# A change to a kernel

A Trainium2 kernel in raw Bass. Each change is traced through the code before it is run; then its result is given, and at the end why.

## The inputs

From the reference program:

~~~python
kernel_name = 'mk_gnn_preln_d1_gnn_r32_3dbe6e'
~~~

The reference program's inputs, by name, type and shape:

~~~text
x: float32 [625, 768]
src: int32 [20000]
dst: int32 [20000]
L0_gnn_W1s: float32 [768, 768]
L0_gnn_b1s: float32 [768]
L0_gnn_W1d: float32 [768, 768]
L0_gnn_b1d: float32 [768]
L0_gnn_attn1: float32 [8, 96]
L0_gnn_ln1_w: float32 [768]
L0_gnn_ln1_b: float32 [768]
L0_gnn_Wos: float32 [768, 768]
L0_gnn_bos: float32 [768]
L0_gnn_Wod: float32 [768, 768]
L0_gnn_bod: float32 [768]
L0_gnn_attno: float32 [1, 768]
L0_gnn_lno_w: float32 [768]
L0_gnn_lno_b: float32 [768]
~~~

## The kernel

This version passes the check below. Parts that the changes do not touch are left out, as marked.

~~~python
import concourse.bass as bass
from concourse import mybir
from contextlib import ExitStack
def gnn_kernel(nc, x, src, dst, W1s, b1s, W1d, b1d, attn1, ln1_w, ln1_b,
               Wos, bos, Wod, bod, attno, lno_w, lno_b, out):
    f32, bf16, i32 = mybir.dt.float32, mybir.dt.bfloat16, mybir.dt.int32
    ALU, ACT, AX = mybir.AluOpType, mybir.ActivationFunctionType, mybir.AxisListType
    ds = bass.ds
    P = 128
    N, D = x.shape
    E = src.shape[0]
    NC = -(-N // P)
    NLAST = N - (NC - 1) * P
    KC = D // P
    H1 = attn1.shape[0]
    G = 4
    QT = -(-((E + (G - 1) * N) // G) // P)
    ROW = D + 8
    HALF = ROW // 2
    EP = 125
    ET = E // EP
    assert EP * ET == E and N <= NC * P and QT * P * G >= E
    LO = 32
    HI = NC * P // LO
    NEG = -1.0e30
    EPS = 1e-5
    RING = 3
    LOOPS = QT // RING
    SIX = 2 * RING
    ITEMS = QT + NC - 1
    src_sorted = nc.dram_tensor("src_sorted", [E + ET, 1], i32).ap()
    src_win = nc.dram_tensor("src_win", [E + 1, G], i32).ap()
    fs_table = [nc.dram_tensor(f"fs_table{l}", [NC * P, ROW], f32).ap() for l in range(2)]
    fd_table = [nc.dram_tensor(f"fd_table{l}", [NC * P, ROW], f32).ap() for l in range(2)]
    h_saved = nc.dram_tensor("h_saved", [P, NC * D], f32).ap()
    ctx = ExitStack()
    with ctx:
        def sb(name, shape, dt=f32):
            return ctx.enter_context(nc.sbuf_tensor(name, shape, dt))
        def sem(name):
            return ctx.enter_context(nc.semaphore(name))
        vres = sb("vres", [P, QT, ROW])
        gring = sb("gring", [P, RING, G, ROW])
        fring = sb("fring", [P, RING, ROW])
# ... lines 45 to 48 left out
        srcq = sb("srcq", [P, QT, G], i32)
        dstrow = sb("dstrow", [P, QT], i32)
        dstq = sb("dstq", [P, QT])
        ident = sb("ident", [P, P])
        slotidx = sb("slotidx", [P, RING, G + 1], i32)
# ... lines 54 to 66 left out
        ps = ctx.enter_context(nc.psum_tensor("ps", [P, 8, 512], f32))
# ... lines 68 to 73 left out
            def __init__(self, flat):
                self.flat, self.at = flat, 0
# ... lines 76 to 92 left out
        xt = cv([NC, D])
# ... lines 94 to 100 left out
        lnw, lnb = lnwb[:, 0:D], lnwb[:, D:2 * D]
        stats = cv([NC, 12])
        mv = cv([NC, 2])
        rstd = cv([NC])
        shift = cv([NC])
# ... lines 106 to 111 left out
        oh_hi = cv([ET, HI], bf16)
# ... lines 113 to 120 left out
        digitf = ch([2, ET])
# ... lines 122 to 141 left out
        first = cz([2, NC])
# ... lines 143 to 157 left out
        iota_lo = cz([P])
# ... lines 159 to 172 left out
            v["sm"] = cg([QT, 2])
            v["back"] = cg([2, H])
            v["w"] = cg([QT, H])
            v["iota"] = cg([P])
            v["hot"] = cg([RING, P])
            v["zrow"] = cg([512], bf16)
            return v
        wts = gflat[:, 0:2 * KC * D].rearrange("p (m k n) -> p m k n", m=2, k=KC)
        edges_in = sem("edges_in")
        x_in = sem("x_in")
        pad_ready = sem("pad_ready")
        params_in = [sem(f"params_in{l}") for l in range(2)]
        attn_in = sem("attn_in")
        ln_in = sem("ln_in")
        weights_in = [[sem(f"weights_in{l}_{m}") for m in range(2)] for l in range(2)]
        consts_ready = sem("consts_ready")
        pool_step = sem("pool_step")
        dve_step = sem("dve_step")
        act_step = sem("act_step")
        digits_ready = sem("digits_ready")
# ... lines 193 to 210 left out
        var_ready = sem("var_ready")
        sd_ready = sem("sd_ready")
        h_ready = [sem(f"h_ready{l}") for l in range(2)]
        norm_ready = sem("norm_ready")
# ... lines 215 to 218 left out
        proj_read = sem("proj_read")
        tbl_ready = sem("tbl_ready")
        tbl_stored = [sem(f"tbl_stored{k}") for k in range(4)]
        prep_done = sem("prep_done")
        idx_ready = [sem(f"idx_ready{l}") for l in range(2)]
        rows_in_a = [[sem(f"rows_in_a{l}_{r}") for r in range(RING)] for l in range(2)]
        rows_in_b = [[sem(f"rows_in_b{l}_{r}") for r in range(RING)] for l in range(2)]
# ... lines 226 to 231 left out
        sum_mm = [sem(f"sum_mm{l}") for l in range(2)]
# ... lines 233 to 240 left out
        w_mm = sem("w_mm")
        w_ready = sem("w_ready")
        wT_ready = sem("wT_ready")
        comb_const = sem("comb_const")
        hot_ready = [sem(f"hot_ready{l}") for l in range(2)]
        item_mm = [sem(f"item_mm{l}") for l in range(2)]
        mean_ready = sem("mean_ready")
        elu_exp = sem("elu_exp")
        kept_in = sem("kept_in")
        y_ready = sem("y_ready")
        y_stored = sem("y_stored")
        heads = (H1, 1)
        ACT_EDGES = (G - 1, G)
        PER = (12, 10)
        params = ((W1s, b1s, W1d, b1d, attn1, ln1_w, ln1_b), (Wos, bos, Wod, bod, attno, lno_w, lno_b))
        class Link:
            def __init__(self, eng, s):
                self.eng, self.s, self.n = eng, s, 0
            def __call__(self, ins):
                self.need(self.note(ins))
            def note(self, ins):
                self.n += 1
                ins.then_inc(self.s, 1)
                return self.n
            def need(self, count):
                self.eng.wait_ge(self.s, count)
        def bc(ap, axis, n):
            v = ap.unsqueeze(axis)
            shape = list(v.shape)
            shape[axis] = n
            return v.to_broadcast(shape)
        def stored_target(l, k):
            per_layer = len([n for n in range(2 * NC) if n % 4 == k])
            return 16 * per_layer * (l + 1)
        def kept(c):
            return fflat[:, c * D:(c + 1) * D] if c < RING else zflat[:, (c - RING) * D:(c - RING + 1) * D]
        def gmx(l):
            return gmax[:, :, :] if l == 0 else gmax[:, :, :].rearrange("p t h -> p (t h)")[:, 0:QT].unsqueeze(2)
        block = ctx.enter_context(nc.Block())
        @block.sync
        def _(sp):
            sp.dma_start(dst_e[0:EP, :], dst.rearrange("(p t) -> p t", t=ET)).then_inc(edges_in, 16)
            sp.wait_ge(consts_ready, 1)
            sp.dma_start(dst_n[0:EP - 1, :], dst[1:1 + (EP - 1) * ET].rearrange("(p t) -> p t", t=ET))\
                .then_inc(edges_in, 16)
            sp.dma_start(dst_n[EP - 1:EP, 0:ET - 1], dst[1 + (EP - 1) * ET:E].rearrange("(a t) -> a t", a=1))\
                .then_inc(edges_in, 16)
            sp.dma_start(src_e[0:EP, :], src.rearrange("(p t) -> p t", t=ET)).then_inc(edges_in, 16)
            sp.dma_start(xt[:, 0:NC - 1, :], x[0:(NC - 1) * P, :].rearrange("(c p) d -> p c d", p=P))\
                .then_inc(x_in, 16)
            sp.wait_ge(pad_ready, 1)
            sp.dma_start(xt[0:NLAST, NC - 1, :], x[(NC - 1) * P:N, :]).then_inc(x_in, 16)
            def load_biases(l):
                for to, of in ((bias[:, 0, :], params[l][1]), (bias[:, 1, :], params[l][3])):
                    sp.dma_start(to, of.partition_broadcast(P)).then_inc(params_in[l], 16)
            def load_attention(l):
                sp.dma_start(a08[:, :], params[l][4].rearrange("h d -> (h d)").partition_broadcast(P))\
                    .then_inc(attn_in, 16)
            def load_weights(l, which=(0, 1)):
                for m in which:
                    sp.dma_start(wts[:, m, :, :], params[l][2 * m].rearrange("(k p) n -> p k n", p=P))\
                        .then_inc(weights_in[l][m], 16)
            load_weights(0, (0,))
            load_biases(0)
            load_attention(0)
            load_weights(0, (1,))
            sp.wait_ge(edges_in, 64)
            sp.dma_start(src_sorted[0:E, :].rearrange("(p t) a -> p (t a)", t=ET), src_e[0:EP, :])\
                .then_inc(src_copied, 16)
            sp.dma_start(src_sorted[E:E + ET, :].rearrange("(a t) o -> a (t o)", a=1), srcwin[0:1, 0:ET])\
                .then_inc(src_copied, 16)
            sp.wait_ge(order_known, 1)
            sp.dma_start(srcwin[0:EP, 0:ET], src_sorted[0:E, :].rearrange("(p t) a -> p (t a)", t=ET))\
# ... lines 314 to 323 left out
            for l in range(2):
                for n in range(2 * NC):
                    c, m = n // 2, n % 2
                    to = (fs_table, fd_table)[m][l]
                    sp.wait_ge(tbl_ready, 2 * NC * l + n + 1)
                    sp.dma_start(to[c * P:(c + 1) * P, :], tbl[:, n % 4, :]).then_inc(tbl_stored[n % 4], 16)
                sp.wait_ge(dlt_ready[l], QT)
                if l == 0:
                    load_attention(1)
                    sp.wait_ge(h_stored, 16)
                    sp.dma_start(fflat[:, 0:RING * D], h_saved[:, 0:RING * D]).then_inc(kept_in, 16)
                    sp.dma_start(zflat[:, 0:(NC - RING) * D], h_saved[:, RING * D:NC * D]).then_inc(kept_in, 16)
                else:
                    sp.dma_start(fflat[:, 0:RING * D].rearrange("p (c d) -> p c d", c=RING),
                                 x[0:RING * P, :].rearrange("(c p) d -> p c d", p=P)).then_inc(kept_in, 16)
                    for c in range(RING, NC):
                        k = P if c < NC - 1 else NLAST
                        sp.dma_start(kept(c)[0:k, :], x[c * P:c * P + k, :]).then_inc(kept_in, 16)
                sp.wait_ge(item_mm[l], ITEMS)
                sp.dma_start(lnw, params[l][5].partition_broadcast(P)).then_inc(ln_in, 16)
                sp.dma_start(lnb, params[l][6].partition_broadcast(P)).then_inc(ln_in, 16)
                if l == 0:
                    load_weights(1)
                    load_biases(1)
            for c in range(NC):
                k = P if c < NC - 1 else NLAST
                sp.wait_ge(y_ready, c + 1)
                sp.dma_start(out[c * P:c * P + k, :], xt[0:k, c, :]).then_inc(y_stored, 16)
            sp.wait_ge(y_stored, 16 * NC)
        @block.gpsimd
        def _(po):
            step = Link(po, pool_step)
            def take_wait(k=0):
                return nc.gpsimd.tensor_tensor(turn[:, k + 1:k + 2], turn[:, 0:1], turn[:, 0:1], ALU.add)
            step(nc.gpsimd.memset(turn[:, :], 0))
            step(nc.gpsimd.memset(dst_n[96:P, :], 1 << 20))
            nc.gpsimd.memset(srcwin[:, :], 0).then_inc(consts_ready, 1)
            step(nc.gpsimd.memset(ident[:, :], 0.0))
            step(nc.gpsimd.affine_select(out=ident[:, :], in_=ident[:, :], compare_op=ALU.not_equal, fill=1.0,
# ... lines 363 to 375 left out
            step(nc.gpsimd.iota(qidx, pattern=[[P, QT]], base=0, channel_multiplier=1,
                                allow_small_or_imprecise_dtypes=True))
            nc.gpsimd.memset(zeroQ, 0.0).then_inc(consts_ready, 1)
            po.wait_ge(src_copied, 32)
            po.wait_ge(flag_ready, 1)
            not_sorted = po.value_load(flag[0:1, 0:1])
            with po.If(not_sorted > 0):
                with po.Fori(0, ET) as i:
                    po.wait_ge(pos_ready, i + 1)
                    take_wait().then_inc(turn_done, 1)
                    po.indirect_dma_start(src_sorted, bass.IndirectOffsetOnAxis(ap=pos_i[0:EP, :], axis=0),
                                          src_c[0:EP, :], None).then_inc(scattered, 16)
                    po.wait_ge(turn_done, i + 1)
                po.wait_ge(scattered, 16 * ET)
                po.sem_inc(order_known, 1)
            with po.Else():
                po.sem_inc(order_known, 1)
            po.wait_ge(win_stored, 32)
            po.wait_ge(e0_ready, 1)
            for t in range(QT):
                po.indirect_dma_start(srcq[:, t, :], None, src_win,
                                      bass.IndirectOffsetOnAxis(ap=e0i[:, t:t + 1], axis=0)).then_inc(srcq_in, 16)
            po.wait_ge(srcq_in, 16 * QT)
            def gathers(l, t, u, trip, first):
                if first:
                    for k in range(4):
                        po.wait_ge(tbl_stored[k], stored_target(l, k))
                nc.gpsimd.tensor_copy(slotidx[:, u, 0:G],
                                      srcq[:, ds(t, 1), :].rearrange("p a g -> p (a g)"))\
                    .then_inc(idx_ready[l], 1)
                nc.gpsimd.tensor_copy(slotidx[:, u, G:G + 1], dstrow[:, ds(t, 1)]).then_inc(idx_ready[l], 1)
                po.wait_ge(idx_ready[l], t * 2 + 2)
                if not first:
                    po.wait_ge(sum_mm[l], (t - RING) * G + 2)
                take_wait()
                po.indirect_dma_start(fring[:, u, :], None, fd_table[l],
                                      bass.IndirectOffsetOnAxis(ap=slotidx[:, u, G:G + 1], axis=0))\
                    .then_inc(rows_in_a[l][u], 16)
                for j in range(G):
                    if j == 2 and not first:
                        po.wait_ge(sum_mm[l], (t - RING + 1) * G)
                        take_wait(1)
                    po.indirect_dma_start(gring[:, u, j, :], None, fs_table[l],
                                          bass.IndirectOffsetOnAxis(ap=slotidx[:, u, j:j + 1], axis=0))\
                        .then_inc((rows_in_a, rows_in_b)[j // 2][l][u], 16)
            def linear(l, t, u, trip):
                H = heads[l]
                po.wait_ge(rows_in_a[l][u], (trip + 1) * 48)
                po.wait_ge(rows_in_b[l][u], (trip + 1) * 32)
                nc.gpsimd.tensor_tensor(lin[:, u, :, 0:H], gring[:, u, :, D:D + H],
                                        bc(fring[:, u, D:D + H], 1, G), ALU.add).then_inc(lin_step[l], 1)
                po.wait_ge(lin_step[l], t + 1)
                po.wait_ge(prep_done, 1)
                mk = mask[:, ds(t, 1), :].rearrange("p a g -> p (a g)")
                nc.gpsimd.tensor_tensor(lin[:, u, :, 0:H], lin[:, u, :, 0:H],
                                        bc(mk, 2, H), ALU.add).then_inc(lin_ready[l], 1)
            def weigh3(t, u):
                po.wait_ge(exp_done[0], t + 1)
                row = gring[:, u, G - 1, 0:D].rearrange("p (h d) -> p h d", h=H1)
                nc.gpsimd.tensor_tensor(row, row, bc(gring[:, u, G - 1, D:D + H1], 2, D // H1), ALU.mult)\
                    .then_inc(prod3_ready, 1)
            for l in range(2):
                gathers(l, 0, 0, 0, True)
                gathers(l, 1, 1, 0, True)
                linear(l, 0, 0, 0)
                gathers(l, 2, 2, 0, True)
                if l == 0:
                    weigh3(0, 0)
                linear(l, 1, 1, 0)
                with po.Fori(1, LOOPS) as i:
                    for u in range(RING):
                        gathers(l, i * RING + u, u, i, False)
                        if l == 0:
                            weigh3(i * RING + (u - 2), (u - 2) % RING)
                        prev = (u - 1) % RING
                        linear(l, i * RING + (u - 1), prev, i if u else i - 1)
                for t in range(LOOPS * RING, QT):
                    gathers(l, t, t % RING, t // RING, False)
                    if l == 0:
                        weigh3(t - 2, (t - 2) % RING)
                    linear(l, t - 1, (t - 1) % RING, (t - 1) // RING)
                linear(l, QT - 1, (QT - 1) % RING, (QT - 1) // RING)
                if l == 0:
                    weigh3(QT - 2, (QT - 2) % RING)
                    weigh3(QT - 1, (QT - 1) % RING)
                cb = combine_views(heads[l])
                po.wait_ge(sum_mm[l], (QT - 1) * G)
                nc.gpsimd.memset(cb["zrow"][0:1, :], 0.0).then_inc(comb_const, 1)
                nc.gpsimd.iota(cb["iota"], pattern=[[1, P]], base=0, channel_multiplier=0,
                               allow_small_or_imprecise_dtypes=True).then_inc(comb_const, 1)
        @block.scalar
        def _(act):
            step = Link(act, act_step)
            def sqrt_var(n, of):
                act.wait_ge(var_ready, n)
                nc.scalar.activation(of, of, ACT.Sqrt).then_inc(sd_ready, 1)
            def copy_hT(l, c):
                act.wait_ge(hT_mm, NC * l + c + 1)
                b = 2 * (c % 2)
                nc.scalar.activation(hT[:, :, c * P:(c + 1) * P],
                                     psf[:, b * 512:b * 512 + D].rearrange("p (k n) -> p k n", k=KC),
                                     ACT.Copy).then_inc(hT_ready, 1)
            def weigh(l, t, u):
                H = heads[l]
                act.wait_ge(dlt_ready[l], t + 1)
                if l == 0:
                    nc.scalar.activation(gring[:, u, :, D:D + H], dlt[:, u, :, 0:H], ACT.Exp).then_inc(exp_done[l], 1)
                    act.wait_ge(exp_done[l], t + 1)
                    for j in range(ACT_EDGES[l]):
                        for h in range(H):
# ... lines 486 to 489 left out
                else:
                    nc.scalar.activation(dlt[:, u, :, 0:1], dlt[:, u, :, 0:1], ACT.Exp).then_inc(exp_done[l], 1)
                    act.wait_ge(exp_done[l], t + 1)
                    for j in range(G):
                        nc.scalar.activation(gring[:, u, j, :], gring[:, u, j, :], ACT.Copy,
                                             scale=dlt[:, u, j, 0:1]).then_inc(prod_ready[l], 1)
            def save(l, t, u):
                act.wait_ge(sum_mm[l], (t + 1) * G)
                b = 2 * u
                row = vres[:, ds(t, 1), :].rearrange("p a n -> p (a n)")
                nc.scalar.activation(row[:, 0:HALF], ps[:, b, 0:HALF], ACT.Copy)
                nc.scalar.activation(row[:, HALF:ROW], ps[:, b + 1, 0:HALF], ACT.Copy).then_inc(sum_saved[l], 1)
            sqrt_var(1, rstd)
            act.wait_ge(norm_ready, 1)
            for c in range(NC):
                nc.scalar.activation(ht[:, c, :], xt[:, c, :], ACT.Relu, bias=shift[:, c:c + 1],
                                     scale=rstd[:, c:c + 1]).then_inc(h_ready[0], 1)
            for c in range(NC):
                copy_hT(0, c)
            for l in range(2):
                for k in range(4):
                    act.wait_ge(tbl_stored[k], stored_target(l, k))
                weigh(l, 0, 0)
                for t in range(1, RING):
                    weigh(l, t, t)
                    save(l, t - 1, t - 1)
                with act.Fori(1, LOOPS) as i:
# ... lines 517 to 522 left out
                save(l, QT - 1, (QT - 1) % RING)
                cb = combine_views(heads[l])
                act.wait_ge(w_arg, l + 1)
                nc.scalar.activation(cb["mT"][0:QT, :, :], cb["mT"][0:QT, :, :], ACT.Exp).then_inc(wT_ready, 1)
                for c in range(NC):
                    act.wait_ge(mean_ready, NC * l + c + 1)
                    step(nc.scalar.activation(expneg[:, c, :], xt[:, c, :], ACT.Relu, scale=-1.0))
                    nc.scalar.activation(expneg[:, c, :], expneg[:, c, :], ACT.Exp, scale=-1.0).then_inc(elu_exp, 1)
                for c in range(NC):
                    sqrt_var(NC * l + c + 2, rstd[:, c:c + 1])
                    if l == 0 and c:
                        copy_hT(1, c - 1)
                if l == 0:
                    copy_hT(1, NC - 1)
        @block.vector
        def _(ve):
            step = Link(ve, dve_step)
            tt, ts = nc.vector.tensor_tensor, nc.vector.tensor_scalar
            def pick(to, of, less):
                part = picked[:, :]
                step(nc.vector.memset(to[:, :], 0.0))
                for c in range(NC):
                    step(ts(part, chunkof[:, c:c + QT], float(c), None, ALU.is_equal))
                    if less:
                        step(nc.vector.scalar_tensor_tensor(part, of, -less * c, part, ALU.add, ALU.mult))
                    else:
                        step(tt(part, of, part, ALU.mult))
                    step(tt(to[:, c:c + QT], to[:, c:c + QT], part, ALU.add))
            def var_of(c):
                for k in range(2):
                    got = step.note(nc.vector.bn_stats(stats[:, c, 6 * k:6 * k + 6],
                                                       xt[:, c, k * (D // 2):(k + 1) * (D // 2)]))
                return got
            nc.vector.memset(xt[96:P, NC - 1, :], 0.0).then_inc(pad_ready, 1)
            step(nc.vector.memset(zero8, 0.0))
            def table_consts(l):
                ve.wait_ge(attn_in, 16 * (l + 1))
                step(ts(a02, a08[:, :], 0.2, None, ALU.mult))
                step(ts(a08[:, :], a08[:, :], 0.8, None, ALU.mult))
                for k in range(4):
                    step(nc.vector.memset(tbl[:, k, D:ROW], 1.0))
            def table(l, n):
                H = heads[l]
                m, k = n % 2, n % 4
                ve.wait_ge(params_in[l], 32)
                if n >= 4:
                    ve.wait_ge(tbl_stored[k], stored_target(l, k) - 16 * (len(range(n, 2 * NC, 4))))
                ve.wait_ge(proj_mm, 2 * NC * l + n + 1)
                b = 4 + 2 * (n % 2)
                for hf in range(2):
                    last = tt(tbl[:, k, hf * (D // 2):(hf + 1) * (D // 2)], ps[:, b + hf, 0:D // 2],
                              bias[:, m, hf * (D // 2):(hf + 1) * (D // 2)], ALU.add)
                    if hf == 0:
                        step.note(last)
                last.then_inc(proj_read, 1)
                ve.wait_ge(proj_read, 2 * NC * l + n + 1)
                step(tt(tmp, tbl[:, k, 0:D], a02, ALU.mult))
                nc.vector.reduce_sum(tbl[:, k, D:D + H], tmp.rearrange("p (h d) -> p h d", h=H),
                                     axis=AX.X).then_inc(tbl_ready, 1)
                ve.wait_ge(tbl_ready, 2 * NC * l + n + 1)
            ve.wait_ge(edges_in, 64)
            ve.wait_ge(consts_ready, 2)
            step(tt(unsorted_e[0:EP, :], dst_e[0:EP, :], dst_n[0:EP, :], ALU.is_gt))
            step(nc.vector.reduce_sum(nodecnt[0:EP, :], unsorted_e[0:EP, :], axis=AX.X))
            step(ts(digit[0:EP, 0, :], dst_e[0:EP, :], LO - 1, None, ALU.bitwise_and))
            step(ts(digit[0:EP, 1, :], dst_e[0:EP, :], LO.bit_length() - 1, None, ALU.logical_shift_right))
            step(nc.vector.tensor_copy(digitf[0:EP, :, :], digit[0:EP, :, :]))
            tt(oh_lo[0:EP, :, :], bc(iota_lo[0:EP, 0:LO], 1, ET), bc(digitf[0:EP, 0, :], 2, LO),
               ALU.is_equal).then_inc(digits_ready, 1)
            ve.wait_ge(x_in, 32)
            for c in range(NC):
                step.need(var_of(c))
                step(nc.vector.bn_aggr(mv[:, c, :], stats[:, c, :]))
            ts(rstd.unsqueeze(2), mv[:, :, 1:2], EPS, None, ALU.add).then_inc(var_ready, 1)
            ve.wait_ge(sd_ready, 1)
            step(nc.vector.reciprocal(rstd, rstd))
            nc.vector.scalar_tensor_tensor(shift, mv[:, :, 0], -1.0, rstd, ALU.mult, ALU.mult).then_inc(norm_ready, 1)
            tt(oh_hi[0:EP, :, :], bc(iota_lo[0:EP, 0:HI], 1, ET), bc(digitf[0:EP, 1, :], 2, HI),
               ALU.is_equal).then_inc(digits_ready, 1)
            table_consts(0)
            table(0, 0)
            ve.wait_ge(hist_done, 1)
            nc.vector.tensor_copy(flag[0:1, :], ps[0:1, 1, 0:1]).then_inc(flag_ready, 1)
            nc.vector.tensor_copy(cnt32[0:LO, :], ps[0:LO, 0, 0:HI]).then_inc(prep_in, 1)
            ve.wait_ge(hist_done, 2)
            step(nc.vector.tensor_copy(cnt[:, 0, :], ps[:, 2, 0:NC]))
            step(ts(cnt_i, cnt[:, 0, :], float(G - 1), None, ALU.add))
            step(ts(cnt_i, cnt_i, G.bit_length() - 1, None, ALU.logical_shift_right))
# ... lines 611 to 623 left out
            with ve.If(not_sorted > 0):
                for c in range(NC):
                    ts(rank[:, c, :], ident[:, :], first[:, 0, c:c + 1], None, ALU.mult).then_inc(base_in, 1)
                ve.wait_ge(base_mm, 1)
                nc.vector.tensor_copy(base.rearrange("p a b -> p (a b)"), psf[:, 0:NC * P])\
                    .then_inc(base_in, 1)
                with ve.Fori(0, ET) as i:
# ... lines 631 to 633 left out
                    tt(jd, oh_lo[0:EP, ds(i, 1), :].to_broadcast([EP, HI, LO]),
                       bc(oh_hi[0:EP, ds(i, 1), :].rearrange("p a c -> p (a c)"), 2, LO), ALU.mult).then_inc(joint_ready, 1)
                    ve.wait_ge(joint_mm, i + 1)
                    flat = lambda v: v[0:EP, :, :].rearrange("p a b -> p (a b)")
                    tt(flat(rank), psf[0:EP, 0:NC * P], flat(base), ALU.add).then_inc(base_in, 1)
                    ve.wait_ge(base_in, NC + 2 + i * 7)
                    tt(flat(rank), flat(rank), flat(joint), ALU.mult).then_inc(base_in, 1)
                    ve.wait_ge(base_in, NC + 3 + i * 7)
                    nc.vector.reduce_sum(pos_f[0:EP, :], flat(rank), axis=AX.X).then_inc(base_in, 1)
                    ve.wait_ge(base_in, NC + 4 + i * 7)
                    nc.vector.tensor_copy(pos_i[0:EP, :], pos_f[0:EP, :]).then_inc(base_in, 1)
# ... lines 645 to 664 left out
            step(tt(wB[:, :, 2, :], ohB[:, 0:NC, :], bc(cnt[:, 1, :], 2, QT), ALU.mult))
            tt(wB2, ohB[:, NC:2 * NC, :], bc(cnt[:, 0, :], 2, QT), ALU.mult).then_inc(prep_in, 1)
            ve.wait_ge(win_in, 32)
            for j in range(G):
# ... lines 669 to 684 left out
            step(tt(left, q[:, 3, :], e0, ALU.subtract))
            ts(e0i, e0, float(E), None, ALU.min).then_inc(e0_ready, 1)
            table(0, 1)
            step(tt(mask[:, :, :], bc(iota4, 1, QT), bc(left, 2, G), ALU.is_ge))
# ... lines 689 to 701 left out
            def logits(l, t, u, trip, first=False):
                H = heads[l]
# ... lines 704 to 706 left out
                def mark(ins):
                    k[0] += 1
                    ins.then_inc(loop_step[l], 1)
                    return k[0]
                def need(count):
                    ve.wait_ge(loop_step[l], base + count)
                def add(j):
                    return mark(tt(z[:, j % 2, :], gring[:, u, j, 0:D], fring[:, u, 0:D], ALU.add))
                def weigh(j):
                    kw = dict(accum_out=redu[:, j, 0:1]) if l else {}
                    if j < G - 1 or l:
                        return mark(nc.vector.scalar_tensor_tensor(z[:, j % 2, :], z[:, j % 2, :], 0.0, a08[:, :],
                                                                   ALU.max, ALU.mult, **kw))
                    halves = lambda v: v.rearrange("p (h n) -> p h n", h=2)
                    ve.wait_ge(z_added, t + 1)
                    nc.vector.scalar_tensor_tensor(halves(z[:, j % 2, :]), ps[:, 6:8, 0:D // 2], 0.0, halves(a08[:, :]),
                                                   ALU.max, ALU.mult, **kw).then_inc(z_used, 1)
                def total(j):
                    return mark(nc.vector.tensor_reduce(redu[:, j, :], z[:, j % 2, :].rearrange("p (h d) -> p h d", h=H),
                                                        axis=AX.X, op=ALU.add))
                ago = not first
                tl, ul = t - 1, (u - 1) % RING
                def logit():
                    ve.wait_ge(lin_ready[l], tl + 1)
                    return mark(tt(lgt[:, :, 0:H], redu[:, :, 0:H], lin[:, ul, :, 0:H], ALU.add))
                def largest():
                    return mark(nc.vector.tensor_reduce(mnow[:, 0:H], lgt[:, :, 0:H].rearrange("p g h -> p h g"),
                                                        axis=AX.X, op=ALU.max))
# ... lines 735 to 766 left out
                else:
                    ve.wait_ge(rows_in_b[l][u], (trip + 1) * 32)
                    need(b1)
                    a3 = add(3)
# ... lines 771 to 777 left out
            def finish(l, t, u):
                H = heads[l]
                tt(dlt[:, u, :, 0:H], lgt[:, :, 0:H], bc(mnow[:, 0:H], 1, G), ALU.subtract).then_inc(dlt_ready[l], 1)
                nc.vector.tensor_copy(gmx(l)[:, ds(t, 1), :].rearrange("p a h -> p (a h)"), mnow[:, 0:H])\
                    .then_inc(gmax_saved[l], 1)
            def segments(l):
                H = heads[l]
                cb = combine_views(H)
                T = QT
# ... lines 787 to 790 left out
                step(nc.vector.tensor_copy(dq, ps[0:T, 2, 0:P]))
                ve.wait_ge(sum_mm[l], (QT - 2) * G)
                step(nc.vector.memset(brk[0:T, :], 1.0))
                step(tt(b3[:, :, 1:P], bc(dq[:, 1:P], 1, H), bc(dq[:, 0:P - 1], 1, H), ALU.not_equal))
# ... lines 795 to 798 left out
                step(nc.vector.tensor_tensor_scan(fl(cb["fwd"]), brk[0:T, 0:H * P], fl(cb["mT"]), NEG, ALU.add, ALU.max))
                ve.wait_ge(sum_mm[l], (QT - 1) * G)
                step(nc.vector.tensor_tensor_scan(fl(cb["seg"])[:, ::-1], brk[0:T, 1:H * P + 1][:, ::-1],
                                                  fl(cb["fwd"])[:, ::-1], NEG, ALU.add, ALU.max))
# ... lines 803 to 833 left out
            def hot(l, i, u, first, scale_tile):
                H = heads[l]
# ... lines 836 to 852 left out
            def nodes(l):
                H = heads[l]
# ... lines 855 to 859 left out
                for c in range(NC):
                    pc = psf[:, c * D:(c + 1) * D].rearrange("p (h d) -> p h d", h=H)
                    tt(xt[:, c, :].rearrange("p (h d) -> p h d", h=H), pc, bc(dn[:, c, :], 2, D // H), ALU.mult)\
                        .then_inc(mean_ready, 1)
                ve.wait_ge(kept_in, (32, 32 + 16 * (1 + NC - RING))[l])
                for c in range(NC + 1):
                    b = c - 1
                    if c < NC:
                        v = xt[:, c, :]
                        ve.wait_ge(mean_ready, NC * l + c + 1)
                        ve.wait_ge(elu_exp, NC * l + c + 1)
                        now = step.note(nc.vector.scalar_tensor_tensor(v, v, 0.0, expneg[:, c, :], ALU.max, ALU.add))
                    if c:
                        w = xt[:, b, :]
                        ve.wait_ge(sd_ready, NC * l + b + 2)
                        ago = step.note(nc.vector.reciprocal(rstd[:, b:c], rstd[:, b:c]))
                    if c < NC:
                        step.need(now)
                        if l == 0:
                            now = step.note(nc.vector.scalar_tensor_tensor(v, v, -1.0, kept(c), ALU.add, ALU.add))
                        else:
                            now = step.note(ts(v, v, -1.0, None, ALU.add))
                    if c:
                        step.need(ago)
# ... lines 884 to 887 left out
                    if c:
                        ve.wait_ge(ln_in, 32 * (l + 1))
                        step.need(ago)
                        ago = step.note(tt(w, w, lnw, ALU.mult))
                    if c < NC:
                        step.need(now)
                        now = step.note(nc.vector.bn_aggr(mv[:, c, :], stats[:, c, :]))
                    if c:
                        step.need(ago)
                        if l == 0:
                            tt(ht[:, b, :], w, lnb, ALU.add).then_inc(h_ready[1], 1)
                        else:
                            ago = step.note(tt(w, w, lnb, ALU.add))
                    if c < NC:
                        step.need(now)
                        ts(rstd[:, c:c + 1], mv[:, c, 1:2], EPS, None, ALU.add).then_inc(var_ready, 1)
                    if c and l:
                        step.need(ago)
                        tt(w, w, kept(b), ALU.add).then_inc(y_ready, 1)
                    if l == 0 and c == NC - 2:
                        table_consts(1)
                        table(1, 0)
            for l in range(2):
                for n in range(1 if l else 2, 2 * NC):
                    table(l, n)
                for t in range(RING):
                    logits(l, t, t, 0, t == 0)
                with ve.Fori(1, LOOPS) as i:
                    for u in range(RING):
                        logits(l, i * RING + u, u, i)
                for t in range(LOOPS * RING, QT):
                    logits(l, t, t % RING, t // RING)
                H, u, n = heads[l], (QT - 1) % RING, QT * PER[l] - 2
# ... lines 921 to 924 left out
                nc.vector.tensor_reduce(mnow[:, 0:H], lgt[:, :, 0:H].rearrange("p g h -> p h g"),
                                        axis=AX.X, op=ALU.max).then_inc(loop_step[l], 1)
                ve.wait_ge(loop_step[l], n + 2)
                finish(l, QT - 1, u)
# ... lines 929 to 938 left out
        def _(te):
            mm = nc.tensor.matmul
            def transposes(l, c):
                te.wait_ge(h_ready[l], c + 1)
                if c >= 2:
                    te.wait_ge(hT_ready, NC * l + c - 1)
                for k in range(KC):
                    b = 2 * (c % 2) * 512 + k * P
                    last = nc.tensor.transpose(psf[:, b:b + P], ht[:, c, k * P:(k + 1) * P], ident[:, :])
                last.then_inc(hT_mm, 1)
# ... lines 949 to 965 left out
            te.wait_ge(hT_ready, 2)
            te.wait_ge(digits_ready, 2)
            for k in range(ET):
                mm(ps[0:LO, 0, 0:HI], oh_lo[0:EP, k, :], oh_hi[0:EP, k, :], start=(k == 0), stop=(k == ET - 1))
            mm(ps[:, 1, 0:1], ones[0:EP, :], nodecnt[0:EP, :], start=True, stop=True).then_inc(hist_done, 1)
            te.wait_ge(prep_in, 1)
            for r in range(P // LO):
# ... lines 973 to 977 left out
            mm(ps[:, 1, 0:2 * NC], ones, c2, start=True, stop=True)
            mm(ps[:, 3, 0:2 * NC], tri_strict, c2, start=True, stop=True).then_inc(prep_mm, 1)
            te.wait_ge(flag_ready, 1)
            not_sorted = te.value_load(flag[0:1, 0:1])
# ... lines 982 to 1006 left out
            mm(ps[:, 2, 0:4 * QT], ones, fi, start=True, stop=True)
            mm(ps[:, 3, 0:4 * QT], tri_incl, fi, start=True, stop=True).then_inc(prep_mm, 1)
            project(0, 2)
            te.wait_ge(e0_ready, 1)
            transposes(0, 2)
            def add_rows(l, t, u, trip, first):
                if l:
                    return
                te.wait_ge(rows_in_a[l][u], (trip + 1) * 48)
                te.wait_ge(rows_in_b[l][u], (trip + 1) * 32)
                if not first:
                    te.wait_ge(z_used, t)
                for hf in range(2):
                    at = slice(hf * (D // 2), (hf + 1) * (D // 2))
                    mm(ps[:, 6 + hf, 0:D // 2], ident[:, :], gring[:, u, G - 1, at], start=True, stop=False)
                    last = mm(ps[:, 6 + hf, 0:D // 2], ident[:, :], fring[:, u, at], start=False, stop=True)
                last.then_inc(z_added, 1)
            def sums(l, t, u, first):
                if not first:
                    te.wait_ge(sum_saved[l], t - (RING - 1))
                for j in range(G):
                    if j < ACT_EDGES[l]:
                        te.wait_ge(prod_ready[l], t * ACT_EDGES[l] + (j + 1))
                    else:
                        te.wait_ge(prod3_ready, t + 1)
                    for hf in range(2):
                        last = mm(ps[:, 2 * u + hf, 0:HALF], ident[:, :], gring[:, u, j, hf * HALF:(hf + 1) * HALF],
                                  start=(j == 0), stop=(j == G - 1), skip_group_check=True)
                    last.then_inc(sum_mm[l], 1)
            def item_trip(l, i0, n):
                why = "the items are made on the chip within these bounds"
                _, where = nc.values_load_multi_w_load_instructions(
                    items[0:1, ds(i0, n), :].rearrange("p i k -> p (i k)"), engines=(mybir.EngineType.PE,),
                    min_val=0, max_val=QT - 1, skip_runtime_bounds_check_because=why)
                for u in range(n):
                    C = nc.s_assert_within(where[2 * u + 1], 0, NC - 1, skip_runtime_bounds_check_because=why)
                    item(l, i0 + u, u % RING, where[2 * u], C)
            def item(l, i, u, T, C):
                cb = combine_views(heads[l])
                te.wait_ge(hot_ready[l], i + 1)
                te.wait_ge(comb_const, 2 * l + 2)
                row = vres[:, ds(T, 1), :].rearrange("p a n -> p (a n)")
                third = D // 3
                for k in range(3):
                    mm(psf[:, ds(C * D + k * third, third)], cb["hot"][:, u, :], row[:, k * third:(k + 1) * third],
                       start=False, stop=False, skip_group_check=True)
                dn = row[:, D:ROW] if l == 0 else row[:, D + 1:D + 2]
                mm(psf[:, ds(C * 8 + NC * D, dn.shape[1])], cb["hot"][:, u, :], dn,
                   start=False, stop=False, skip_group_check=True).then_inc(item_mm[l], 1)
            for l in range(2):
                H = heads[l]
# ... lines 1058 to 1094 left out
                def clear(b):
                    mm(ps[:, b, :], cb["zrow"][0:1, 0:P], cb["zrow"][0:1, :], start=True, stop=False,
                       skip_group_check=True)
# ... lines 1098 to 1109 left out
_INS = ['x', 'src', 'dst', 'L0_gnn_W1s', 'L0_gnn_b1s', 'L0_gnn_W1d', 'L0_gnn_b1d', 'L0_gnn_attn1', 'L0_gnn_ln1_w',
        'L0_gnn_ln1_b', 'L0_gnn_Wos', 'L0_gnn_bos', 'L0_gnn_Wod', 'L0_gnn_bod', 'L0_gnn_attno', 'L0_gnn_lno_w',
        'L0_gnn_lno_b']
def kernel(**inputs):
# ... lines 1114 to 1119 left out
    for name in _INS:
        a = _np.ascontiguousarray(inputs[name])
        arrays[f"in_{name}_dram"] = a
        args.append(nc.dram_tensor(f"in_{name}_dram", a.shape, _mybir.dt.from_np(a.dtype), kind="ExternalInput").ap())
    out = nc.dram_tensor("out_0_dram", inputs['x'].shape, _mybir.dt.float32, kind="ExternalOutput").ap()
# ... lines 1125 to 1128 left out
~~~

## The check

Each version is built for the chip and then run in the instruction-level simulator with its race detector on. The run must end, and the outputs must be finite and agree with the reference within bounds. A version can fail by a data race, a semaphore race, a deadlock, NaN or inf, wrong values, a read of memory that it has not written, or a refusal by the build. The simulator fills memory that was never written with NaN and refuses most reads of bytes that still belong to an earlier tile.

## Change 1, to the kernel above

~~~diff
--- before.py
+++ after.py
@@ -179,7 +179,7 @@
             return v
         wts = gflat[:, 0:2 * KC * D].rearrange("p (m k n) -> p m k n", m=2, k=KC)
         edges_in = sem("edges_in")
-        x_in = sem("x_in")
+        x_in = [sem(f"x_in{k}") for k in range(3)]
         pad_ready = sem("pad_ready")
         params_in = [sem(f"params_in{l}") for l in range(2)]
         attn_in = sem("attn_in")
@@ -247,6 +247,7 @@
         mean_ready = sem("mean_ready")
         elu_exp = sem("elu_exp")
         kept_in = sem("kept_in")
+        kept_biased = sem("kept_biased")
         y_ready = sem("y_ready")
         y_stored = sem("y_stored")
         heads = (H1, 1)
@@ -286,10 +287,7 @@
             sp.dma_start(dst_n[EP - 1:EP, 0:ET - 1], dst[1 + (EP - 1) * ET:E].rearrange("(a t) -> a t", a=1))\
                 .then_inc(edges_in, 16)
             sp.dma_start(src_e[0:EP, :], src.rearrange("(p t) -> p t", t=ET)).then_inc(edges_in, 16)
-            sp.dma_start(xt[:, 0:NC - 1, :], x[0:(NC - 1) * P, :].rearrange("(c p) d -> p c d", p=P))\
-                .then_inc(x_in, 16)
-            sp.wait_ge(pad_ready, 1)
-            sp.dma_start(xt[0:NLAST, NC - 1, :], x[(NC - 1) * P:N, :]).then_inc(x_in, 16)
+            sp.dma_start(xt[:, 0, :], x[0:P, :]).then_inc(x_in[0], 16)
             def load_biases(l):
                 for to, of in ((bias[:, 0, :], params[l][1]), (bias[:, 1, :], params[l][3])):
                     sp.dma_start(to, of.partition_broadcast(P)).then_inc(params_in[l], 16)
@@ -301,6 +299,10 @@
                     sp.dma_start(wts[:, m, :, :], params[l][2 * m].rearrange("(k p) n -> p k n", p=P))\
                         .then_inc(weights_in[l][m], 16)
             load_weights(0, (0,))
+            sp.dma_start(xt[:, 1:NC - 1, :], x[P:(NC - 1) * P, :].rearrange("(c p) d -> p c d", p=P))\
+                .then_inc(x_in[1], 16)
+            sp.wait_ge(pad_ready, 1)
+            sp.dma_start(xt[0:NLAST, NC - 1, :], x[(NC - 1) * P:N, :]).then_inc(x_in[2], 16)
             load_biases(0)
             load_attention(0)
             load_weights(0, (1,))
@@ -396,23 +398,46 @@
                 po.indirect_dma_start(srcq[:, t, :], None, src_win,
                                       bass.IndirectOffsetOnAxis(ap=e0i[:, t:t + 1], axis=0)).then_inc(srcq_in, 16)
             po.wait_ge(srcq_in, 16 * QT)
-            def gathers(l, t, u, trip, first):
-                if first:
-                    for k in range(4):
-                        po.wait_ge(tbl_stored[k], stored_target(l, k))
+            def first_gathers(l):
+                for t in range(RING):
+                    nc.gpsimd.tensor_copy(slotidx[:, t, 0:G], srcq[:, t, :]).then_inc(idx_ready[l], 1)
+                    nc.gpsimd.tensor_copy(slotidx[:, t, G:G + 1], dstrow[:, t:t + 1]).then_inc(idx_ready[l], 1)
+                for k in (0, 2):
+                    po.wait_ge(tbl_stored[k], stored_target(l, k))
+                po.wait_ge(idx_ready[l], 2 * RING)
+                take_wait()
+                def sources(t):
+                    for j in range(G):
+                        po.indirect_dma_start(gring[:, t, j, :], None, fs_table[l],
+                                              bass.IndirectOffsetOnAxis(ap=slotidx[:, t, j:j + 1], axis=0))\
+                            .then_inc((rows_in_a, rows_in_b)[j // 2][l][t], 16)
+                def destinations(t):
+                    po.indirect_dma_start(fring[:, t, :], None, fd_table[l],
+                                          bass.IndirectOffsetOnAxis(ap=slotidx[:, t, G:G + 1], axis=0))\
+                        .then_inc(rows_in_a[l][t], 16)
+                sources(0)
+                sources(1)
+                for k in (1, 3):
+                    po.wait_ge(tbl_stored[k], stored_target(l, k))
+                take_wait(1)
+                destinations(0)
+                destinations(1)
+                linear(l, 0, 0, 0)
+                destinations(2)
+                sources(2)
+            def gathers(l, t, u, trip):
                 nc.gpsimd.tensor_copy(slotidx[:, u, 0:G],
                                       srcq[:, ds(t, 1), :].rearrange("p a g -> p (a g)"))\
                     .then_inc(idx_ready[l], 1)
                 nc.gpsimd.tensor_copy(slotidx[:, u, G:G + 1], dstrow[:, ds(t, 1)]).then_inc(idx_ready[l], 1)
                 po.wait_ge(idx_ready[l], t * 2 + 2)
-                if not first:
-                    po.wait_ge(sum_mm[l], (t - RING) * G + 2)
+                po.wait_ge(sum_mm[l], (t - RING) * G + 2)
                 take_wait()
                 po.indirect_dma_start(fring[:, u, :], None, fd_table[l],
                                       bass.IndirectOffsetOnAxis(ap=slotidx[:, u, G:G + 1], axis=0))\
                     .then_inc(rows_in_a[l][u], 16)
                 for j in range(G):
-                    if j == 2 and not first:
+                    if j == 2:
                         po.wait_ge(sum_mm[l], (t - RING + 1) * G)
                         take_wait(1)
                     po.indirect_dma_start(gring[:, u, j, :], None, fs_table[l],
@@ -435,22 +460,19 @@
                 nc.gpsimd.tensor_tensor(row, row, bc(gring[:, u, G - 1, D:D + H1], 2, D // H1), ALU.mult)\
                     .then_inc(prod3_ready, 1)
             for l in range(2):
-                gathers(l, 0, 0, 0, True)
-                gathers(l, 1, 1, 0, True)
-                linear(l, 0, 0, 0)
-                gathers(l, 2, 2, 0, True)
+                first_gathers(l)
                 if l == 0:
                     weigh3(0, 0)
                 linear(l, 1, 1, 0)
                 with po.Fori(1, LOOPS) as i:
                     for u in range(RING):
-                        gathers(l, i * RING + u, u, i, False)
+                        gathers(l, i * RING + u, u, i)
                         if l == 0:
                             weigh3(i * RING + (u - 2), (u - 2) % RING)
                         prev = (u - 1) % RING
                         linear(l, i * RING + (u - 1), prev, i if u else i - 1)
                 for t in range(LOOPS * RING, QT):
-                    gathers(l, t, t % RING, t // RING, False)
+                    gathers(l, t, t % RING, t // RING)
                     if l == 0:
                         weigh3(t - 2, (t - 2) % RING)
                     linear(l, t - 1, (t - 1) % RING, (t - 1) // RING)
@@ -463,6 +485,10 @@
                 nc.gpsimd.memset(cb["zrow"][0:1, :], 0.0).then_inc(comb_const, 1)
                 nc.gpsimd.iota(cb["iota"], pattern=[[1, P]], base=0, channel_multiplier=0,
                                allow_small_or_imprecise_dtypes=True).then_inc(comb_const, 1)
+            po.wait_ge(ln_in, 64)
+            po.wait_ge(kept_in, 32 + 16 * (1 + NC - RING))
+            for c in range(NC):
+                nc.gpsimd.tensor_tensor(kept(c), kept(c), lnb, ALU.add).then_inc(kept_biased, 1)
         @block.scalar
         def _(act):
             step = Link(act, act_step)
@@ -499,12 +525,19 @@
                 row = vres[:, ds(t, 1), :].rearrange("p a n -> p (a n)")
                 nc.scalar.activation(row[:, 0:HALF], ps[:, b, 0:HALF], ACT.Copy)
                 nc.scalar.activation(row[:, HALF:ROW], ps[:, b + 1, 0:HALF], ACT.Copy).then_inc(sum_saved[l], 1)
-            sqrt_var(1, rstd)
-            act.wait_ge(norm_ready, 1)
-            for c in range(NC):
+            def h_of(c):
+                act.wait_ge(norm_ready, c + 1)
                 nc.scalar.activation(ht[:, c, :], xt[:, c, :], ACT.Relu, bias=shift[:, c:c + 1],
                                      scale=rstd[:, c:c + 1]).then_inc(h_ready[0], 1)
-            for c in range(NC):
+            sqrt_var(1, rstd[:, 0:1])
+            h_of(0)
+            copy_hT(0, 0)
+            for c in range(1, NC):
+                sqrt_var(c + 1, rstd[:, c:c + 1])
+                if c > 1:
+                    h_of(c - 1)
+            h_of(NC - 1)
+            for c in range(1, NC):
                 copy_hT(0, c)
             for l in range(2):
                 for k in range(4):
@@ -529,7 +562,7 @@
                     step(nc.scalar.activation(expneg[:, c, :], xt[:, c, :], ACT.Relu, scale=-1.0))
                     nc.scalar.activation(expneg[:, c, :], expneg[:, c, :], ACT.Exp, scale=-1.0).then_inc(elu_exp, 1)
                 for c in range(NC):
-                    sqrt_var(NC * l + c + 2, rstd[:, c:c + 1])
+                    sqrt_var(NC * (l + 1) + c + 1, rstd[:, c:c + 1])
                     if l == 0 and c:
                         copy_hT(1, c - 1)
                 if l == 0:
@@ -553,6 +586,16 @@
                     got = step.note(nc.vector.bn_stats(stats[:, c, 6 * k:6 * k + 6],
                                                        xt[:, c, k * (D // 2):(k + 1) * (D // 2)]))
                 return got
+            def deviation(c):
+                ve.wait_ge(x_in[0 if c == 0 else 2 if c == NC - 1 else 1], 16)
+                step.need(var_of(c))
+                step(nc.vector.bn_aggr(mv[:, c, :], stats[:, c, :]))
+                ts(rstd[:, c:c + 1], mv[:, c, 1:2], EPS, None, ALU.add).then_inc(var_ready, 1)
+            def normalizer(c):
+                ve.wait_ge(sd_ready, c + 1)
+                step(nc.vector.reciprocal(rstd[:, c:c + 1], rstd[:, c:c + 1]))
+                nc.vector.scalar_tensor_tensor(shift[:, c:c + 1], mv[:, c, 0:1], -1.0, rstd[:, c:c + 1],
+                                               ALU.mult, ALU.mult).then_inc(norm_ready, 1)
             nc.vector.memset(xt[96:P, NC - 1, :], 0.0).then_inc(pad_ready, 1)
             step(nc.vector.memset(zero8, 0.0))
             def table_consts(l):
@@ -587,18 +630,17 @@
             step(ts(digit[0:EP, 0, :], dst_e[0:EP, :], LO - 1, None, ALU.bitwise_and))
             step(ts(digit[0:EP, 1, :], dst_e[0:EP, :], LO.bit_length() - 1, None, ALU.logical_shift_right))
             step(nc.vector.tensor_copy(digitf[0:EP, :, :], digit[0:EP, :, :]))
+            deviation(0)
+            tt(oh_hi[0:EP, :, :], bc(iota_lo[0:EP, 0:HI], 1, ET), bc(digitf[0:EP, 1, :], 2, HI),
+               ALU.is_equal).then_inc(digits_ready, 1)
+            normalizer(0)
             tt(oh_lo[0:EP, :, :], bc(iota_lo[0:EP, 0:LO], 1, ET), bc(digitf[0:EP, 0, :], 2, LO),
                ALU.is_equal).then_inc(digits_ready, 1)
-            ve.wait_ge(x_in, 32)
-            for c in range(NC):
-                step.need(var_of(c))
-                step(nc.vector.bn_aggr(mv[:, c, :], stats[:, c, :]))
-            ts(rstd.unsqueeze(2), mv[:, :, 1:2], EPS, None, ALU.add).then_inc(var_ready, 1)
-            ve.wait_ge(sd_ready, 1)
-            step(nc.vector.reciprocal(rstd, rstd))
-            nc.vector.scalar_tensor_tensor(shift, mv[:, :, 0], -1.0, rstd, ALU.mult, ALU.mult).then_inc(norm_ready, 1)
-            tt(oh_hi[0:EP, :, :], bc(iota_lo[0:EP, 0:HI], 1, ET), bc(digitf[0:EP, 1, :], 2, HI),
-               ALU.is_equal).then_inc(digits_ready, 1)
+            for c in range(1, NC):
+                deviation(c)
+                if c > 1:
+                    normalizer(c - 1)
+            normalizer(NC - 1)
             table_consts(0)
             table(0, 0)
             ve.wait_ge(hist_done, 1)
@@ -871,7 +913,7 @@
                         now = step.note(nc.vector.scalar_tensor_tensor(v, v, 0.0, expneg[:, c, :], ALU.max, ALU.add))
                     if c:
                         w = xt[:, b, :]
-                        ve.wait_ge(sd_ready, NC * l + b + 2)
+                        ve.wait_ge(sd_ready, NC * (l + 1) + b + 1)
                         ago = step.note(nc.vector.reciprocal(rstd[:, b:c], rstd[:, b:c]))
                     if c < NC:
                         step.need(now)
@@ -897,18 +939,17 @@
                         if l == 0:
                             tt(ht[:, b, :], w, lnb, ALU.add).then_inc(h_ready[1], 1)
                         else:
-                            ago = step.note(tt(w, w, lnb, ALU.add))
+                            ve.wait_ge(kept_biased, b + 1)
+                            tt(w, w, kept(b), ALU.add).then_inc(y_ready, 1)
                     if c < NC:
                         step.need(now)
                         ts(rstd[:, c:c + 1], mv[:, c, 1:2], EPS, None, ALU.add).then_inc(var_ready, 1)
-                    if c and l:
-                        step.need(ago)
-                        tt(w, w, kept(b), ALU.add).then_inc(y_ready, 1)
-                    if l == 0 and c == NC - 2:
-                        table_consts(1)
-                        table(1, 0)
+                    if l == 0 and c >= NC - 2 and c < NC:
+                        if c == NC - 2:
+                            table_consts(1)
+                        table(1, c - (NC - 2))
             for l in range(2):
-                for n in range(1 if l else 2, 2 * NC):
+                for n in range(2, 2 * NC):
                     table(l, n)
                 for t in range(RING):
                     logits(l, t, t, 0, t == 0)
~~~

### Trace

1. The hunks, in order.
- `x_in` becomes three semaphores, and `kept_biased` is new.
- SP: the load of `xt` is split into chunk 0, chunks 1..NC-2 and the last chunk; the last two move behind `load_weights(0, (0,))`.
- Pool: `first_gathers` replaces the `first` branch of `gathers`. It touches `slotidx`, `gring`, `fring`, `idx_ready`, `tbl_stored`, `rows_in_a/b`.
- Pool tail: `kept(c)` has `lnb` added to it.
- ACT: per-chunk `sqrt_var`, `h_of` and an early `copy_hT(0, 0)`; the later `var_ready` counts are shifted.
- DVE: `deviation` and `normalizer` per chunk, with `oh_hi` and `oh_lo` swapped.
- DVE `nodes`: the `sd_ready` count, the final add, and `table(1, 1)` pulled into the node loop. The main loop starts at n = 2.

2. Sizes. `third = D // 3` must cover D, and D is a multiple of 128. `HALF = (D+8)/2` must fit 512 columns, so D ≤ 1016 and D is 384 or 768. The split in halves over two banks suggests 768: KC = 6, ROW = 776. `psf` needs NC·D + 8·NC ≤ 4096, and NC = 5 gives 3880. The steps below use D = 768 and NC = 5, and the deciding one is repeated in general form.

3. The x load. Does any chunk reach DVE unloaded? `deviation(c)` waits on `x_in[0]`, `x_in[1]` or `x_in[2]`, each raised by exactly one DMA to 16. The last chunk still follows `sp.wait_ge(pad_ready, 1)`, and `pad_ready` comes from the first DVE instruction. Each semaphore has one DMA, so a full 16 means landed.

4. Counts of `var_ready`, `sd_ready` and `norm_ready`. The opening gives 5 increments of `var_ready`; ACT waits for 1..5. Layer 0 nodes give 6..10, and `NC * (l + 1) + c + 1` is 6 at l=0, c=0 and 15 at l=1, c=4. The wait on `sd_ready`, `NC * (l + 1) + b + 1`, matches.

5. Can ACT and DVE block each other at the opening? DVE runs deviation(0), oh_hi, normalizer(0), oh_lo, deviation(1), deviation(2), normalizer(1), and so on to deviation(4), normalizer(3), normalizer(4). ACT runs sqrt 1, h 0, copy_hT(0,0), sqrt 2, sqrt 3, h 1, sqrt 4, h 2, sqrt 5, h 3, h 4. normalizer(1) needs sqrt 2 only, and h 1 needs normalizer(1), which follows deviation(2). `copy_hT(0, 0)` needs the transposes of chunk 0, which need `h_ready[0]` at 1. The PE lines around `project` are left out, but nothing printed makes that transpose wait for a later chunk. No cycle shows.

6. The swap of `oh_hi` and `oh_lo`. Both follow the step that writes `digitf`, and PE waits for `digits_ready` at 2, which needs both. Could late `oh_lo` meet bytes that ACT now writes? PE reads `oh_lo` only after `hT_ready` 2, when those bytes had already been written in the old order too, so they cannot be shared with the early chunks of `ht` or `hT`. Closed as far as the printed lines go.

7. The tail on Pool. `ln_in` reaches 64 only with all four DMAs, and `kept_in` its full total likewise. Operands are SBUF fp32, legal for GpSimd. DVE reads `kept(b)` after `kept_biased` b+1, after `step.need(ago)` on the product with `lnw`. The sum equals the old one.

8. `table(1, 1)` at c = 4. It waits for `proj_mm` 12. `h_ready[1]` has 4 of 5 by then, and `var_ready` for c=4 precedes it. Projection n=1 needs chunk 0 of `hT`, copied by ACT at its c = 1. The PE order for layer 1 is left out; nothing printed shows a need for chunk 4.

9. `slotidx` and `dstrow` in `first_gathers`. The copies now precede the `tbl_stored` waits. In layer 1, the old gathers that read `slotidx` were all awaited in `linear`. In layer 0, `dstrow` used to be covered by the table waits, since tables n ≥ 2 follow DVE's preparation; now only `e0_ready` covers it. Its writer is left out, so this stays open: a race if it is written after `e0i`, harmless if before.

10. The gathers into `gring`. Formerly Pool waited for all four `tbl_stored[k]` before writing any slot. Now `for k in (0, 2):` comes first, and then `sources(0)` and `sources(1)` are issued. Is `gring` free then? The weights live in `wts = gflat[:, 0:2 * KC * D]`, with m=0 in columns 0..4607 and m=1 in 4608..9215. `gflat` is by name the flat view of `gring` (its line is left out); `gring` has 3·4·776 = 9312 columns, which fits that. Slot 0 is columns 0..3103 and slot 1 is 3104..6207. So `sources(1)` overwrites 4608..6207, the start of the m=1 weights.

11. What orders the last reader of m=1? Table n uses m = n % 2, so n=9 reads m=1. The k in (0, 2) stores are n = 0, 2, 4, 6, 8. The last, n=8, needs `tbl_ready` 9, which needs `proj_mm` 9, the projection of n=8. Projection n=9 is what raises `proj_mm` to 10, and only table 9, stored under k = 1, waits for that. Pool waits for k = 1 and 3 only after `sources(1)`.

12. Could another wait cover it? `idx_ready` is Pool's own, and `take_wait()` is Pool's own add on `turn`. The Trainium skill says that matmuls complete in program order, so 8 done says nothing of 9. Table 8 follows table 7's `proj_read`, which can only let projection 9 start. The fixed DMA latency of about 2 µs makes harm unlikely in time, but it is not an order.

13. Does the overlap depend on D? The two slots cover 8(D+8) columns and m=1 starts at D²/128. They are apart only for D of about 1032 or more, beyond the bound of 1016. At D=384, m=1 is 1152..2303 and the slots reach 3135. The overlap holds for either size, and in both layers, since `first_gathers(l)` is the same.

14. Slot 2 and `fring`. `destinations` and `sources(2)` follow the waits on k = 1 and 3, so projection 9 is done before them. `linear(l, 0, 0, 0)` waits 48 and 32, matching three and two DMAs.

15. Weighing. The counts and the node tail hold. The certain fault is the removed wait: the indirect DMAs of `sources(1)` write weight bytes that the last odd projection reads, with no semaphore between them, first met in layer 0. The `dstrow` question would be the same class and would come slightly earlier. The numbers would probably still come out right, so the expected failure is the race detector's report of a data race. The remaining doubt is the unseen body of `project` and the `gflat` line.

Verdict before the run: it fails with a data race (chance of passing: 21 in 100).

### Result

The version failed with a data race.

~~~text
RaceCondition: Single-core race (core 0)
WRITE(gring) without proper synchronization with prior op READ(gring) which is PE instruction #318, but this WRITE is only synchronized with PE instructions through #317. The current op is SDMA packets on SWDGE queue 0 (qPoolDynamic) engines 0,1,2,3,4,5,6,7,8,9,10,11,12,13,14,15 (#48 on engine 0).
Prior Instruction I-3503 :  PE Matmult wait:S[proj_read]>=8 out=[dt.float32@ps_set+3072:[[4096, 128], [1, 384]]] in=[dt.float32@gring_set+4608:[[9312, 128], [1, 384]], dt.float32@vres_set+8192:[[33368, 128], [1, 128]]] start_tensor_calc=True stop_tensor_calc=False tile_size=(128, 128) tile_position=(0, 0) 
Current Instruction I-370 :  PL DMACopy out=[dt.float32@gring_set+3880:[[9312, 128], [1, 776]]] in=[dt.float32@fs_table0_set:[[776, 640], [1, 776]], dt.int32@slotidx_set+6:[[15, 128], [1, 1]], R[Pool_last_index_368]] queue=qPoolDynamic mode=Copy oob_is_err=True cce_op=AluOpType.bypass single_packet=False ant_dge_precooked=False  update:S[rows_in_a0_1]+=16
~~~

## Trying a fix

Steps 10 and 11 found this. The write at gring+3880 is slot 1's second source row and spans 3880..4655, so it enters the m=1 weights that PE instruction #318 reads from 4608. The k = 1 and 3 waits must precede `sources(1)`; `sources(0)` can stay early.

~~~diff
--- before.py
+++ after.py
@@ -417,9 +417,9 @@
                         .then_inc(rows_in_a[l][t], 16)
                 sources(0)
-                sources(1)
                 for k in (1, 3):
                     po.wait_ge(tbl_stored[k], stored_target(l, k))
                 take_wait(1)
                 destinations(0)
+                sources(1)
                 destinations(1)
                 linear(l, 0, 0, 0)
~~~

The stores under k = 1 and 3 include table 9, which follows the last m=1 projection, so slot 1 is free in both layers. Slot 0 ends at column 3103, inside m=0. Every semaphore total stays the same, and `linear(l, 0, 0, 0)` still finds its five DMAs issued. The remaining risk lies in later parts that the first run never reached: `table(1, 1)` in the node loop, whose PE order is left out, and the Pool tail. Chance of passing: 82 in 100.

The patched version passed the check.

The pass confirms that holding `sources(1)` behind those waits removes the race; the patched version was not run on a chip. The patch cures the fault and gives up the early start of slot 1's source gathers. "The k = 1 and 3 waits must precede `sources(1)`" is too strong: table 9 is stored under k = 1, since 9 % 4 = 1, and the j = 0 row, 3104..3879, touches only m=0. No run tested the other hunks alone.

## Why change 1 failed

Before the change, `for k in range(4)` stood before every first gather, so the store of n=9 proved the last odd projection done. The rule comes from the code: a write into a buffer's other view, where another engine reads those bytes as here, needs a wait or a barrier that proves the last reader of those bytes complete. The Trainium skill's overview adds that engines are tied only by semaphores. A chip could read gathered rows as weights if projection 9 ran late (not run).

The trace in hindsight. The forecast named the real pair. Steps 10 and 11 decided it and hold: the overlap, then the missing order for n=9. Of the four rows of `sources(1)`, j = 1, 2 and 3 reach m=1.

Step 10 took the `gflat` alias from its name, and the remaining doubt in step 15 was that line and the unseen body of `project`; the message bears both out through `gring_set+4608` and `proj_read` 8. Step 12's remark on timing was a guess, not run. Step 7's "The sum equals the old one" is too strong: the product with `lnw` used to get `lnb` and then `kept(b)`, and now `lnb` is added to `kept(b)` first, so the fp32 sum can differ by rounding.

The doubt on `dstrow` in step 9 stands unchanged in the patched version, so the check accepts that read, though its writer stays unseen. Steps 5, 6 and 8 also leaned on left-out lines, and the patched version keeps those hunks. `sources(0)` may stay early because 4 · 776 = 3104 columns fit in the 4608 of m=0, and the store of n=8, under k = 0, proves the last even projection done; at D = 384 they would not, since 4 · 392 = 1568 exceeds 1152.

To carry over. When a wait for several completions is split so that some writes start early, list which bytes each early write overwrites under a buffer's other view, and check that the remaining waits prove the last reader of those bytes complete.
